# A change to a kernel

A Trainium2 kernel in raw Bass. Each change is traced through the code before it is run; then its result is given, and at the end why.

## The inputs

The reference program's inputs, by name, type and shape:

~~~text
x: float32 [8, 128, 256]
ctx_2048: float32 [8, 128, 256]
L0_xattn_Wi: float32 [768, 16]
L0_xattn_bi: float32 [16]
L0_xattn_Wf: float32 [768, 16]
L0_xattn_bf: float32 [16]
L0_xattn_ln_scale: float32 [256]
L0_ffn_w_gate: float32 [1024, 256]
L0_ffn_w_up: float32 [1024, 256]
L0_ffn_w_down: float32 [256, 1024]
~~~

## The kernel

This version passes the check below. Parts that the changes do not touch are left out, as marked.

~~~python
from contextlib import ExitStack
import numpy as np
import concourse.bass as bass
from concourse import mybir
P = 128
B, S, E, NH = 8, 128, 256, 16
DH = E // NH
I = 1024
NJ = 4
HG = NH // NJ
EC = E // P
IC = I // P
VW = 32
EPS_LN, EPS_M, EPS_Q = 1e-5, 1e-6, 1e-5
# ... lines 15 to 20 stand in the diff
F32 = mybir.dt.float32
BF16 = mybir.dt.bfloat16
def after(eng, sem, count):
# ... lines 24 to 30 stand in the diff
        def sem(name):
            return ctx.enter_context(nc.semaphore(name))
        bank = [ctx.enter_context(nc.psum_tensor(f"bank{i}", [P, 512], F32)) for i in range(4)]
        pair = [ctx.enter_context(nc.psum_tensor(f"pair{i}", [P, 1024], F32)) for i in range(2)]
        bank += [pair[0][:, 0:512], pair[0][:, 512:1024], pair[1][:, 0:512], pair[1][:, 512:1024]]
# ... lines 36 to 51 stand in the diff
        mv = sb("mv", [P, B, 2])
        veps = sb("veps", [P, B])
        rstd = sb("rstd", [P, B])
        qt = sb("qt", [P, EC, B, S])
        logits = sb("logits", [P, 2, HG, B, NJ])
        fabs = sb("fabs", [P, S])
# ... lines 58 to 64 left out
        mrow = sb("mrow", [P, S])
        parts = sb("parts", [P, 3, 2, S], BF16)
        rest = sb("rest", [P, 2, 2, S])
        enm = sb("enm", [P, HG, B, NJ])
        vsum = sb("vsum", [P, B * NH])
        vaug = sb("vaug", [P, B * NH, VW])
        glhs = sb("glhs", [15, B * NJ, S], BF16)
# ... lines 72 to 77 stand in the diff
        hout = sb("hout", [P, 2, NH, DH])
# ... lines 79 to 84 stand in the diff
        veps2 = sb("veps2", [P, 2])
        rstd2 = sb("rstd2", [P, 2])
        y = sb("y", [P, 2, E])
# ... lines 88 to 94 stand in the diff
        wsum = sb("wsum", [P, 3])
        wmean = sb("wmean", [P, 3])
        wthr = sb("wthr", [P, 2, 3])
        gsc = sb("gsc", [P, B])
        usc = sb("usc", [P, B])
        xqt = sb("xqt", [P, B, EC, P], BF16)
        sg = wf[0].rearrange("p (u n) -> p u n", u=2)
        hqi = wf[1][:, 0:512].bitcast(BF16)
        hqt = wf[1][:, 512:1024].bitcast(BF16)
        inter = qt[:, 0, :, :].rearrange("p b s -> p (b s)")
        bf1 = cmat[:, 0:2, :].rearrange("p a n -> p (a n)")
        bf2 = cmat[:, 2:4, :].rearrange("p a n -> p (a n)")
        it = dt_[:, 0:2, :].rearrange("p a n -> p (a n)")
# ... lines 108 to 115 stand in the diff
        zero_ok = sem("zero_ok")
        identb_ok = sem("identb_ok")
        indb_ok = sem("indb_ok")
        wkv_ok = sem("wkv_ok")
# ... lines 120 to 122 left out
        rstd_ok = sem("rstd_ok")
        xn_ok = sem("xn_ok")
# ... lines 125 to 130 stand in the diff
        fexp_ok = sem("fexp_ok")
# ... lines 132 to 134 left out
        mrowt_ok = sem("mrowt_ok")
# ... lines 136 to 138 left out
        parts_out = sem("parts_out")
        rows_in = sem("rows_in")
        vsum_ok = sem("vsum_ok")
        vaug_ok = sem("vaug_ok")
        wabs_ok = sem("wabs_ok")
        wtot_ok = sem("wtot_ok")
        wmean_ok = sem("wmean_ok")
        wthr_ok = sem("wthr_ok")
# ... lines 147 to 149 left out
        expo_ok = sem("expo_ok")
        exp_ok = sem("exp_ok")
        mask_ok = sem("mask_ok")
        qk_ok = sem("qk_ok")
        c_ok = sem("c_ok")
# ... lines 155 to 167 left out
        hout_ok = sem("hout_ok")
        hln_ok = sem("hln_ok")
        x1_ok = sem("x1_ok")
# ... lines 171 to 177 left out
        yrec_ok = sem("yrec_ok")
# ... lines 179 to 186 stand in the diff
        inter_ok = sem("inter_ok")
        bf1_ok = sem("bf1_ok")
        bf2_ok = sem("bf2_ok")
        itp_ok = sem("itp_ok")
        it_ok = sem("it_ok")
        had_ok = sem("had_ok")
# ... lines 193 to 195 left out
        hk_ok = sem("hk_ok")
        hq_ok = sem("hq_ok")
        hqi_ok = sem("hqi_ok")
# ... lines 199 to 206 left out
        qk_bank = bank[0:4]
        expo_bank = bank[4:6]
# ... lines 209 to 222 stand in the diff
            sp.wait_ge(indb_ok, 1)
            for h in range(HG):
# ... lines 225 to 242 stand in the diff
            for u in range(2):
# ... lines 244 to 283 stand in the diff
                nc.scalar.copy(hts[:, :], pvt[:, :]).then_inc(hts_ok, 1)
            def square(b):
# ... lines 286 to 332 stand in the diff
            nc.gpsimd.memset(mhalf[:, :], -0.5).then_inc(pool_const, 1)
            for n in range(2):
                sl = slice(4 * n, 4 * n + 4)
# ... lines 336 to 339 left out
                pool.wait_ge(pool_const, 2)
                nc.gpsimd.tensor_tensor(rstd[:, sl], veps[:, sl], mhalf[:, 0:4], ALU.pow).then_inc(rstd_ok, 1)
            nc.gpsimd.memset(glhs[:, :, :], 1.0).then_inc(pool_const, 1)
            nc.gpsimd.memset(vaug[:, :, DH:VW], 0.0).then_inc(zero_ok, 1)
            pool.wait_ge(zero_ok, 1)
            nc.gpsimd.memset(vaug[:, :, DH:DH + 1], 1.0).then_inc(pool_const, 1)
            pool.wait_ge(vsum_ok, 2)
            nc.gpsimd.tensor_tensor(vaug[:, :, 0:DH], v[:, :, :],
# ... lines 348 to 355 stand in the diff
                u = b % 2
# ... lines 357 to 362 stand in the diff
                nc.gpsimd.tensor_tensor(small[:, u, 6, sl], small[:, u, 5, sl], mhalf[:, sl], ALU.pow
                                        ).then_inc(hrs_ok, 1)
                if half == 1:
# ... lines 366 to 419 stand in the diff
                for c in range(EC):
# ... lines 421 to 452 stand in the diff
                after(pe, hts_ok, b)
                for h in range(HG):
                    last = nc.tensor.matmul(pvt[VW * h:VW * h + VW, S * j:S * j + S],
                                            vaug[:, NH * b + HG * j + h, :], cmat[:, j, S * h:S * h + S],
                                            start=True, stop=True)
                last.then_inc(pv_ok, 1)
# ... lines 459 to 484 stand in the diff
                    after(pe, hqt_ok, b - 1)
                else:
                    after(pe, outb_ok, b - 1)
                for k in range(4 * half, 4 * half + 4):
                    last = nc.tensor.transpose(tr2[:, P * k:P * k + P], bf2[:, P * k:P * k + P], ident[:, :])
                last.then_inc(itp_ok, 1)
# ... lines 491 to 497 stand in the diff
                for hf in range(2):
                    for c in range(EC):
                        last = nc.tensor.matmul(banks[hf][:, :], xqt[:, b, c, :],
                                                wq[n][:, I * c + 512 * hf:I * c + 512 * hf + 512],
                                                start=(c == 0), stop=(c == EC - 1))
                last.then_inc(gate_ok if n == 0 else up_ok, 1)
            def hadamard(b):
                pe.wait_ge(it_ok, 2 * (b + 1))
# ... lines 506 to 510 left out
                last.then_inc(had_ok, 1)
            def ints_transposed(b):
                pe.wait_ge(hqi_ok, b + 1)
                pe.wait_ge(it_ok, 2 * min(b + 2, B) - (1 if b + 1 < B else 0))
# ... lines 515 to 517 left out
                last.then_inc(hqtp_ok, 1)
            def down(b):
                pe.wait_ge(hqt_ok, b + 1)
                pe.wait_ge(it_ok, 2 * min(b + 2, B))
                for k in range(IC):
                    last = nc.tensor.matmul(tr2[:, 512:512 + E], hqt[:, P * k:P * k + P],
                                            wq[2][:, E * k:E * k + E], start=(k == 0), stop=(k == IC - 1))
                last.then_inc(down_ok, 1)
# ... lines 526 to 545 stand in the diff
        @block.vector
        def _(dve):
            for n in range(2):
# ... lines 549 to 551 left out
                for b in range(4 * n, 4 * n + 4):
# ... lines 553 to 563 stand in the diff
                    chunked = xn[:, b, :].rearrange("p (c j r) -> p j c r", j=NJ, c=EC)
# ... lines 565 to 580 stand in the diff
                                    ).then_inc(gate_step, 1)
# ... lines 582 to 585 left out
            dve.wait_ge(pool_const, 1)
# ... lines 587 to 595 left out
            nc.vector.tensor_scalar(gm[:, 1, :], mrun[:, :], -1.0, None, ALU.mult).then_inc(gate_step, 1)
            nc.vector.tensor_tensor(mrow[:, :], mrun[:, :], fcum[:, :], ALU.add).then_inc(mrow_ok, 1)
            dve.wait_ge(gate_step, 6)
            for n in range(3):
                cur = gm[:, :, :] if n == 0 else rest[:, n - 1, :, :]
                nc.vector.tensor_copy(parts[:, n, :, :], cur).then_inc(parts_ok, 1)
                if n < 2:
                    dve.wait_ge(parts_ok, n + 1)
# ... lines 604 to 616 stand in the diff
                                        ).then_inc(wneg_ok, 1)
                dve.wait_ge(wneg_ok, n + 1)
                nc.vector.scalar_tensor_tensor(out=wq[n][:, :], in0=wf[n][:, :], scalar=wthr[:, 0, n:n + 1],
                                               in1=wneg[:, :], op0=ALU.is_gt, op1=ALU.subtract
# ... lines 621 to 629 stand in the diff
                if b == 0:
                    dve.wait_ge(enm_ok, 1)
                dve.wait_ge(hsq_ok, b + 1)
                after(dve, hfac_ok, b - 1)
# ... lines 634 to 640 left out
                nc.vector.tensor_tensor(sm[:, 0, :], nat[:, :, DH], sm[:, 0, :], ALU.max).then_inc(den_ok, 1)
# ... lines 642 to 646 left out
                nc.vector.tensor_tensor(sm[:, 3, :], sm[:, 1, :], sm[:, 1, :], ALU.mult).then_inc(rden2_ok, 1)
                dve.wait_ge(rden2_ok, b + 1)
                dve.wait_ge(hvar_ok, b + 1)
                nc.vector.tensor_tensor(sm[:, 4, :], sm[:, 3, :], sm[:, 2, :], ALU.mult).then_inc(hvr_ok, 1)
# ... lines 651 to 661 stand in the diff
                nc.vector.bn_stats(stats2[:, u, :], x1[:, b, :]).then_inc(stats2_ok, 1)
                dve.wait_ge(stats2_ok, b + 1)
                nc.vector.bn_aggr(mv2[:, u, :], stats2[:, u, :]).then_inc(mv2_ok, 1)
                dve.wait_ge(mv2_ok, b + 1)
                nc.vector.tensor_scalar(y[:, u, :], x1[:, b, :], mv2[:, u, 0:1], None, ALU.subtract
                                        ).then_inc(y_ok, 1)
                dve.wait_ge(y_ok, b + 1)
                nc.vector.tensor_reduce(tiny[:, u, 0:1], y[:, u, :], AX.X, ALU.max, apply_absolute_value=True
                                        ).then_inc(ymax_ok, 1)
            def quantise_tokens(b):
                u = b % 2
                ti = tiny[:, u, :]
                dve.wait_ge(rstd2_ok, b + 1)
                dve.wait_ge(ymax_ok, b + 1)
                nc.vector.tensor_scalar(ti[:, 1:2], ti[:, 0:1], rstd2[:, u:u + 1], EPS_Q, ALU.mult, ALU.max
# ... lines 677 to 716 stand in the diff
                after(dve, bf1_ok, 2 * b)
                for hf in range(2):
                    last = nc.vector.tensor_tensor(inter[:, 512 * hf:512 * hf + 512], up2[hf][:, :],
                                                   sg[:, b % 2, 512 * hf:512 * hf + 512], ALU.mult)
                last.then_inc(inter_ok, 1)
            def butterflies(b):
                dve.wait_ge(inter_ok, b + 1)
                after(dve, bf2_ok, 2 * b)
                nc.vector.tensor_tensor(bf1[:, 0:512], inter[:, 0:512], inter[:, 512:I], ALU.add
                                        ).then_inc(bf1_ok, 1)
                nc.vector.tensor_tensor(bf1[:, 512:I], inter[:, 0:512], inter[:, 512:I], ALU.subtract
                                        ).then_inc(bf1_ok, 1)
                dve.wait_ge(bf1_ok, 2 * (b + 1))
                after(dve, itp_ok, 2 * b)
                s4 = bf1[:, :].rearrange("p (a m n) -> p m a n", a=2, m=2)
                d4 = bf2[:, :].rearrange("p (a m n) -> p m a n", a=2, m=2)
                nc.vector.tensor_tensor(d4[:, 0, :, :], s4[:, 0, :, :], s4[:, 1, :, :], ALU.add
                                        ).then_inc(bf2_ok, 1)
                nc.vector.tensor_tensor(d4[:, 1, :, :], s4[:, 0, :, :], s4[:, 1, :, :], ALU.subtract
                                        ).then_inc(bf2_ok, 1)
            def hidden_scale(b):
                u = b % 2
                ft = ftiny[:, u, :]
                dve.wait_ge(had_ok, b + 1)
# ... lines 741 to 750 left out
                nc.vector.tensor_scalar(ft[:, 3:4], ft[:, 2:3], usc[:, b:b + 1], QB, ALU.mult, ALU.mult
                                        ).then_inc(hk_ok, 1)
            def hidden_ints(b):
                dve.wait_ge(hq_ok, b + 1)
                after(dve, hqtp_ok, b)
                nc.vector.tensor_scalar(hqi[:, :], hq[:, :], MAGIC, QB - 1, ALU.subtract, ALU.min
                                        ).then_inc(hqi_ok, 1)
            def result(b):
                u = b % 2
                dve.wait_ge(down_ok, b + 1)
                after(dve, out_done[u], 16 * (b // 2))
# ... lines 762 to 769 stand in the diff
                    hidden_scale(i + 1)
# ... lines 771 to 774 left out
def kernel(**inputs):
# ... lines 776 to 778 left out
    rows = np.arange(E).reshape(NJ, EC, 32).transpose(1, 0, 2).reshape(EC, P)
    ctx_n = f["ctx_2048"]
    wif = np.concatenate([f["L0_xattn_Wi"], f["L0_xattn_Wf"]], axis=1).reshape(3, E, 2 * NH)
    i128 = np.arange(P)
    parity = (i128[:, None] & i128[None, :])
    bits = np.zeros_like(parity)
# ... lines 785 to 813 stand in the diff
~~~

## The check

Each version is built for the chip and then run in the instruction-level simulator with its race detector on. The run must end, and the outputs must be finite and agree with the reference within bounds. A version can fail by a data race, a semaphore race, a deadlock, NaN or inf, wrong values, a read of memory that it has not written, or a refusal by the build. The simulator fills memory that was never written with NaN and refuses most reads of bytes that still belong to an earlier tile.

## Change 1, to the kernel above

~~~diff
--- before.py
+++ after.py
@@ -15,6 +15,8 @@
 QB = 128.0
 MAGIC = 12582912.0
 LOWEST = -3.0e38
+FIRST = P + 6 * 2 * NH + 4
+SECOND = 4 * P + E + HG * S
 ALU = mybir.AluOpType
 ACT = mybir.ActivationFunctionType
 AX = mybir.AxisListType
@@ -24,7 +26,7 @@
     if isinstance(count, int) and count <= 0:
         return
     eng.wait_ge(sem, count)
-def build(nc, x_h, ctx_h, ctxt_h, wgate_h, bias_h, ln_h, wg_h, wu_h, wd_h, ident_h, had_h, ind_h, par_h, out_h, scratch):
+def build(nc, x_h, ctx_h, ctxt_h, first_h, second_h, wg_h, wu_h, wd_h, out_h, scratch):
     with ExitStack() as ctx:
         def sb(name, shape, dt=F32):
             return ctx.enter_context(nc.sbuf_tensor(name, shape, dt))
@@ -36,16 +38,18 @@
         x = sb("x", [P, B, E])
         v = sb("v", [P, B * NH, DH])
         ctxt = sb("ctxt", [P, EC, B, S])
-        wgate = sb("wgate", [P, 3 * EC, 2 * NH])
+        first = sb("first", [P, FIRST])
+        second = sb("second", [P, SECOND])
+        ident = first[:, 0:P]
+        wgate = first[:, P:P + 6 * 2 * NH].rearrange("p (c w) -> p c w", c=3 * EC)
+        bias = first[:, FIRST - 4:FIRST - 2]
+        par = first[:, FIRST - 2:FIRST]
+        had = second[:, 0:4 * P]
+        ln = second[:, 4 * P:4 * P + E]
+        ind = second[0:12, 4 * P + E:SECOND]
         wkv = sb("wkv", [P, EC, 2 * NH])
-        bias = sb("bias", [P, 2])
-        ln = sb("ln", [P, E])
-        ident = sb("ident", [P, P])
         identb = sb("identb", [P, P], BF16)
-        had = sb("had", [P, 4 * P])
-        ind = sb("ind", [12, HG * S])
         indb = sb("indb", [12, HG * S], BF16)
-        par = sb("par", [P, 2])
         ones = sb("ones", [P, P])
         mhalf = sb("mhalf", [P, NH])
         stats = sb("stats", [P, B, 6])
@@ -72,6 +76,8 @@
         grhs = sb("grhs", [15, HG, B * NJ, S], BF16)
         kr = sb("kr", [P, 2, 2, EC, S])
         dt_ = sb("dt", [P, NJ, HG * S])
+        dtiles = [dt_[:, j, :] for j in range(NJ)] + [v[:, 32 * j:32 * j + 32, :].rearrange("p h d -> p (h d)")
+                                                      for j in range(NJ)]
         cmat = sb("cmat", [P, NJ, HG * S])
         hsq = sb("hsq", [P, 2, NH, DH])
         small = sb("small", [P, 2, 8, NH])
@@ -79,6 +85,7 @@
         hln = sb("hln", [P, 2, E])
         x1 = sb("x1", [P, B, E])
         xn = x1
+        logit_rows = cmat[0:2 * NH, 0:2, :]
         hts = sb("hts", [P, HG * S])
         stats2 = sb("stats2", [P, 2, 6])
         mv2 = sb("mv2", [P, 2, 2])
@@ -88,7 +95,6 @@
         tiny = sb("tiny", [P, 2, 8])
         yq = sb("yq", [P, 2, E])
         xq = sb("xq", [P, B, E], BF16)
-        stok = sb("stok", [P, B])
         wf = [sb(f"wf{n}", [P, 2048]) for n in range(3)]
         wneg = sb("wneg", [P, 2048], BF16)
         wq = [sb(f"wq{n}", [P, 2048], BF16) for n in range(3)]
@@ -108,8 +114,8 @@
         hq = dt_[:, 2:4, :].rearrange("p a n -> p (a n)")
         ftiny = sb("ftiny", [P, 2, 6])
         outb = sb("outb", [P, 2, E])
-        const_in = sem("const_in")
-        wgate_in = sem("wgate_in")
+        first_in = sem("first_in")
+        second_in = sem("second_in")
         ctxt_in = sem("ctxt_in")
         v_in = sem("v_in")
         pool_const = sem("pool_const")
@@ -125,6 +131,8 @@
         qtp_ok = sem("qtp_ok")
         qt_ok = sem("qt_ok")
         logitp_ok = sem("logitp_ok")
+        logitr_ok = sem("logitr_ok")
+        logitn_ok = sem("logitn_ok")
         logit_ok = sem("logit_ok")
         gatep_ok = sem("gatep_ok")
         fabs_ok = sem("fabs_ok")
@@ -179,8 +187,7 @@
         yk_ok = sem("yk_ok")
         yq_ok = sem("yq_ok")
         xq_ok = sem("xq_ok")
-        xqt_in = sem("xqt_in")
-        tokscale_ok = sem("tokscale_ok")
+        xqt_in = [sem(f"xqt_in{b}") for b in range(B)]
         gate_ok = sem("gate_ok")
         up_ok = sem("up_ok")
         silu_ok = sem("silu_ok")
@@ -209,14 +216,14 @@
         pvt = bank[6]
         nat = bank[7].rearrange("p (h w) -> p h w", w=VW)
         gate2, up2 = bank[0:2], bank[2:4]
-        had2, tr2 = pair[0], pair[1]
+        tr2, had2 = pair[0], pair[1]
         groups = [(b, j) for b in range(B) for j in range(NJ)]
         NG = len(groups)
         @block.sync
         def _(sp):
             for n in range(2):
                 sp.dma_start(x[:, 4 * n:4 * n + 4, :], x_h[:, 4 * n:4 * n + 4, :]).then_inc(x_in[n], 16)
-            sp.dma_start(ctxt[:, :, :, :], ctxt_h).then_inc(ctxt_in, 16)
+            sp.dma_start(second[:, :], second_h).then_inc(second_in, 16)
             sp.dma_start(v[:, :, :], ctx_h).then_inc(v_in, 16)
             for n, w_h in enumerate((wg_h, wu_h, wd_h)):
                 sp.dma_start(wf[n][:, :], w_h).then_inc(wf_in[n], 16)
@@ -225,18 +232,16 @@
                 sp.dma_start(grhs[0:12, h, :, :], indb[:, S * h:S * h + S].rearrange("r (o s) -> r o s", o=1)
                              .to_broadcast([12, B * NJ, S])).then_inc(ind_in, 16)
             sp.wait_ge(parts_ok, 3)
-            for h in range(HG):
-                sp.dma_start(scratch[h].rearrange("n o g t -> g n o t"), parts[32 * h:32 * h + 32, :, :, :]
-                             ).then_inc(parts_out, 16)
-            sp.wait_ge(parts_out, 16 * HG)
+            sp.dma_start(scratch, parts[:, :, :, :]).then_inc(parts_out, 16)
+            sp.wait_ge(parts_out, 16)
             sp.wait_ge(pool_const, 3)
-            sp.dma_start(grhs[12:15, :, :, :].rearrange("n h g s -> n h (g s)"),
-                         scratch[:, :, 1, :, :].rearrange("h n g s -> n h (g s)")).then_inc(rows_in, 16)
-            sp.dma_start(glhs[0:12, :, :].rearrange("r g t -> r (g t)"),
-                         scratch[:, :, 0, :, :].rearrange("h n g t -> (h n) (g t)")).then_inc(rows_in, 16)
+            sp.dma_start(grhs[12:15, :, :, :].rearrange("n h g s -> n (h g) s"),
+                         scratch[:, :, 1, :].rearrange("p n s -> n p s")).then_inc(rows_in, 16)
+            sp.dma_start(glhs[0:4, :, :], scratch[:, 0, 0, :].rearrange("(h g) t -> h g t", h=HG)
+                         ).then_inc(rows_in, 16)
             for b in range(B):
                 sp.wait_ge(xq_ok, b + 1)
-                sp.dma_start_transpose(xqt[:, b, :, :], xq[:, b, :]).then_inc(xqt_in, 16)
+                sp.dma_start_transpose(xqt[:, b, :, :], xq[:, b, :]).then_inc(xqt_in[b], 16)
             for b in range(B):
                 sp.wait_ge(outb_ok, b + 1)
                 sp.dma_start(out_h[:, b, :], outb[:, b % 2, :]).then_inc(out_done[b % 2], 16)
@@ -244,40 +249,47 @@
                 sp.wait_ge(out_done[u], 16 * B // 2)
         @block.scalar
         def _(act):
-            act.dma_start(ident[:, :], ident_h).then_inc(const_in, 16)
-            act.dma_start(wgate[:, :, :], wgate_h).then_inc(wgate_in, 16)
-            for dst, src in ((par[:, :], par_h), (bias[:, :], bias_h), (ind[:, :], ind_h),
-                             (ln[:, :], ln_h.to_broadcast([P, E])), (had[:, :], had_h)):
-                act.dma_start(dst, src).then_inc(const_in, 16)
+            act.dma_start(first[:, :], first_h).then_inc(first_in, 16)
+            act.dma_start(ctxt[:, :, :, :], ctxt_h).then_inc(ctxt_in, 16)
             for b in range(B):
                 act.wait_ge(qtp_ok, b + 1)
                 nc.scalar.copy(qt[:, :, b, :], bank[4 + b % 2][:, 0:E].rearrange("p (c s) -> p c s", c=EC)
                                ).then_inc(qt_ok, 1)
             def masked_k(b):
                 if b == 0:
-                    act.wait_ge(const_in, 16 * 6)
+                    act.wait_ge(first_in, 16)
                     act.wait_ge(ctxt_in, 16)
                 after(act, qk_ok, NJ * (b - 1))
                 for e in range(2):
                     nc.scalar.activation(kr[:, b % 2, e, :, :], ctxt[:, :, b, :], ACT.Copy, scale=par[:, e:e + 1]
                                          ).then_inc(k_ok, 1)
+            for hf in range(2):
+                act.wait_ge(logitp_ok, hf + 1)
+                nc.scalar.copy(logit_rows[:, hf, :], bank[hf][0:2 * NH, :]).then_inc(logitr_ok, 1)
             masked_k(0)
-            masked_k(1)
             act.wait_ge(gatep_ok, 1)
-            nc.scalar.activation(fabs[:, :], bank[1][:, 0:S], ACT.Abs, bias=bias[:, 1:2]).then_inc(fabs_ok, 1)
+            nc.scalar.activation(fabs[:, :], bank[3][:, 0:S], ACT.Abs, bias=bias[:, 1:2]).then_inc(fabs_ok, 1)
             act.wait_ge(fabs_ok, 1)
             nc.scalar.activation(fexp[:, :], fabs[:, :], ACT.Exp, scale=-1.0).then_inc(fexp_ok, 1)
             act.wait_ge(fexp_ok, 1)
             nc.scalar.activation(fln[:, :], fexp[:, :], ACT.Ln, bias=1.0).then_inc(fln_ok, 1)
             act.wait_ge(mrowt_ok, 1)
-            nc.scalar.activation(enm[:, :, :, :].rearrange("p h b j -> p (h b j)"), bank[3][:, 0:P], ACT.Exp,
+            nc.scalar.activation(enm[:, :, :, :].rearrange("p h b j -> p (h b j)"), bank[1][:, 0:P], ACT.Exp,
                                  scale=-1.0).then_inc(enm_ok, 1)
+            masked_k(1)
             for n in range(3):
                 act.wait_ge(wf_in[n], 16)
                 if n > 0:
                     act.wait_ge(wabs_ok, n)
                 nc.scalar.activation(wneg[:, :], wf[n][:, :], ACT.Abs, accum_out=wsum[:, n:n + 1]
                                      ).then_inc(wabs_ok, 1)
+                if n == 0:
+                    act.wait_ge(parts_out, 16)
+                    act.wait_ge(pool_const, 3)
+                    for k in range(1, 3):
+                        act.dma_start(glhs[HG * k:HG * k + HG, :, :],
+                                      scratch[:, k, 0, :].rearrange("(h g) t -> h g t", h=HG)
+                                      ).then_inc(rows_in, 16)
             def evacuate(b):
                 act.wait_ge(pv_ok, NJ * (b + 1))
                 after(act, nat_ok, b)
@@ -286,47 +298,49 @@
                 act.wait_ge(nat_ok, b + 1)
                 after(act, hvar_ok, b - 1)
                 nc.scalar.activation(hsq[:, b % 2, :, :], nat[:, :, 0:DH], ACT.Square).then_inc(hsq_ok, 1)
-            for n in range(NG + 4):
-                if n < NG:
-                    b, j = groups[n]
+            def exps(b):
+                for j in range(NJ):
+                    n = NJ * b + j
                     act.wait_ge(expo_ok, n + 1)
-                    after(act, c_ok, n - NJ + 1)
-                    nc.scalar.activation(dt_[:, j, :], expo_bank[n % 2][:, :], ACT.Exp).then_inc(exp_ok, 1)
-                    if j == 2 and 0 < b < B - 1:
-                        masked_k(b + 1)
-                if n % NJ == 3 and n >= NJ:
-                    evacuate(n // NJ - 1)
-                if n % NJ == 1 and n >= 2 * NJ:
-                    square(n // NJ - 2)
-            square(B - 1)
-            act.wait_ge(tokscale_ok, 2)
-            for i in range(-2, B):
+                    after(act, c_ok, n - 2 * NJ + 1)
+                    nc.scalar.activation(dtiles[n % (2 * NJ)], expo_bank[n % 2][:, :], ACT.Exp).then_inc(exp_ok, 1)
+            exps(0)
+            for b in range(B + 1):
+                if b >= 1:
+                    square(b - 1)
+                if b + 1 < B:
+                    exps(b + 1)
+                if b + 2 < B:
+                    masked_k(b + 2)
+                if b < B:
+                    evacuate(b)
+            def silu(b):
+                act.wait_ge(gate_ok, b + 1)
+                after(act, inter_ok, b - 1)
+                for hf in range(2):
+                    nc.scalar.activation(sg[:, b % 2, 512 * hf:512 * hf + 512], gate2[hf][:, :], ACT.Silu,
+                                         scale=gsc[:, b:b + 1]).then_inc(silu_ok, 1)
+            def channels(b, half):
+                act.wait_ge(itp_ok, 2 * b + 1 + half)
+                after(act, had_ok, b)
+                nc.scalar.copy(it[:, 512 * half:512 * half + 512], tr2[:, 512 * half:512 * half + 512]
+                               ).then_inc(it_ok, 1)
+            for i in range(-3, B):
                 if 0 <= i + 1 < B:
-                    b = i + 1
-                    act.wait_ge(itp_ok, 2 * b + 1)
-                    after(act, had_ok, b)
-                    nc.scalar.copy(it[:, 0:512], tr2[:, 0:512]).then_inc(it_ok, 1)
-                if i + 2 < B:
-                    b = i + 2
-                    act.wait_ge(gate_ok, b + 1)
-                    after(act, inter_ok, b - 1)
-                    for hf in range(2):
-                        nc.scalar.activation(sg[:, b % 2, 512 * hf:512 * hf + 512], gate2[hf][:, :], ACT.Silu,
-                                             scale=gsc[:, b:b + 1]).then_inc(silu_ok, 1)
+                    channels(i + 1, 0)
+                if i >= 0:
+                    act.wait_ge(hk_ok, i + 1)
+                    after(act, hqi_ok, i)
+                    nc.scalar.activation(hq[:, :], had2[:, :], ACT.Copy, bias=MAGIC, scale=ftiny[:, i % 2, 3:4]
+                                         ).then_inc(hq_ok, 1)
                 if 0 <= i + 1 < B:
-                    b = i + 1
-                    act.wait_ge(itp_ok, 2 * b + 2)
-                    nc.scalar.copy(it[:, 512:I], tr2[:, 512:I]).then_inc(it_ok, 1)
+                    channels(i + 1, 1)
                 if i >= 0:
                     act.wait_ge(hqtp_ok, i + 1)
                     after(act, down_ok, i)
                     nc.scalar.copy(hqt[:, :], tr2.bitcast(BF16)[:, 0:I]).then_inc(hqt_ok, 1)
-                if 0 <= i + 1 < B:
-                    b = i + 1
-                    act.wait_ge(hk_ok, b + 1)
-                    after(act, hqi_ok, b)
-                    nc.scalar.activation(hq[:, :], had2[:, :], ACT.Copy, bias=MAGIC, scale=ftiny[:, b % 2, 3:4]
-                                         ).then_inc(hq_ok, 1)
+                if i + 3 < B:
+                    silu(i + 3)
         @block.gpsimd
         def _(pool):
             nc.gpsimd.memset(ones[:, :], 1.0).then_inc(pool_const, 1)
@@ -348,8 +362,9 @@
                                     vsum[:, :].rearrange("p (h o) -> p h o", o=1).to_broadcast([P, B * NH, DH]),
                                     ALU.add).then_inc(vaug_ok, 1)
             def select(b, j):
-                pool.wait_ge(exp_ok, NJ * b + j + 1)
-                d = dt_[:, j, :].rearrange("p (h s) -> p h s", h=HG)
+                n = NJ * b + j
+                pool.wait_ge(exp_ok, n + 1)
+                d = dtiles[n % (2 * NJ)].rearrange("p (h s) -> p h s", h=HG)
                 nc.gpsimd.affine_select(out=d, in_=d, compare_op=ALU.is_ge, fill=0.0, base=0,
                                         pattern=[[0, HG], [1, S]], channel_multiplier=-1).then_inc(mask_ok, 1)
             def head_factor(b, half):
@@ -357,6 +372,7 @@
                 sl = slice(8 * half, 8 * half + 8)
                 if half == 0:
                     pool.wait_ge(hvr_ok, b + 1)
+                    after(pool, hout_ok, b - 1)
                     nc.gpsimd.tensor_scalar(small[:, u, 5, :], small[:, u, 4, :], 1.0 / DH, EPS_M, ALU.mult,
                                             ALU.add).then_inc(hve_ok, 1)
                     pool.wait_ge(hve_ok, b + 1)
@@ -366,54 +382,27 @@
                     pool.wait_ge(hrs_ok, 2 * b + 2)
                     nc.gpsimd.tensor_tensor(small[:, u, 7, :], small[:, u, 6, :], small[:, u, 1, :], ALU.mult
                                             ).then_inc(hfac_ok, 1)
-            def scaled(b):
-                u = b % 2
-                pool.wait_ge(hout_ok, b + 1)
-                after(pool, x1_ok, b - 1)
-                nc.gpsimd.tensor_tensor(hln[:, u, :], hout[:, u, :, :].rearrange("p h d -> p (h d)"), ln[:, :],
-                                        ALU.mult).then_inc(hln_ok, 1)
             def rstd_ffn(b):
                 u = b % 2
                 pool.wait_ge(mv2_ok, b + 1)
-                after(pool, yk_ok, 2 * (b - 1))
+                after(pool, yk_ok, 3 * (b - 1))
                 nc.gpsimd.tensor_scalar(veps2[:, u:u + 1], mv2[:, u, 1:2], EPS_LN, 1.0, ALU.add, ALU.mult
                                         ).then_inc(veps2_ok, 1)
                 pool.wait_ge(veps2_ok, b + 1)
                 nc.gpsimd.tensor_tensor(rstd2[:, u:u + 1], veps2[:, u:u + 1], mhalf[:, 0:1], ALU.pow
                                         ).then_inc(rstd2_ok, 1)
-            pool.wait_ge(const_in, 16 * 6)
-            for b in range(B + 3):
-                if b < B:
-                    select(b, 0)
-                if 0 <= b - 2 < B:
-                    head_factor(b - 2, 0)
-                if b < B:
-                    select(b, 1)
-                if 0 <= b - 2 < B:
-                    head_factor(b - 2, 1)
-                if b < B:
-                    select(b, 2)
-                if 0 <= b - 3:
-                    rstd_ffn(b - 3)
-                if b < B:
-                    select(b, 3)
-                if 0 <= b - 2 < B:
-                    scaled(b - 2)
+            for b in range(-1, B + 2):
+                if b + 1 < B:
+                    for j in range(NJ):
+                        select(b + 1, j)
+                if 0 <= b - 1 < B:
+                    head_factor(b - 1, 0)
+                    head_factor(b - 1, 1)
+                if 0 <= b - 2:
+                    rstd_ffn(b - 2)
         @block.tensor
         def _(pe):
-            pe.wait_ge(const_in, 16 * 6)
-            pe.wait_ge(wkv_ok, 1)
-            pe.wait_ge(ctxt_in, 16)
-            logit_bank = bank[0].rearrange("p (b w) -> p b w", b=16)[:, 0:B, :]
-            def logits_of(b):
-                pe.wait_ge(qt_ok, b + 1)
-                for c in range(EC):
-                    nc.tensor.matmul(logit_bank[:, b, :], ctxt[:, c, b, :], wkv[:, c, :], start=(c == 0),
-                                     stop=False)
-                for c in range(EC):
-                    last = nc.tensor.matmul(logit_bank[:, b, :], qt[:, c, b, :], wgate[:, c, :], start=False,
-                                            stop=(c == EC - 1))
-                last.then_inc(logitp_ok, 1)
+            pe.wait_ge(first_in, 16)
             for b in range(B):
                 pe.wait_ge(xn_ok, b + 1)
                 after(pe, qt_ok, b - 1)
@@ -421,32 +410,44 @@
                     last = nc.tensor.transpose(bank[4 + b % 2][:, P * c:P * c + P], xn[:, b, P * c:P * c + P],
                                                ident[:, :])
                 last.then_inc(qtp_ok, 1)
-                if b > 0:
-                    logits_of(b - 1)
-            logits_of(B - 1)
+            pe.wait_ge(wkv_ok, 1)
+            pe.wait_ge(ctxt_in, 16)
+            for hf in range(2):
+                for c in range(EC):
+                    nc.tensor.matmul(bank[hf][0:2 * NH, :], wkv[:, c, :], ctxt[:, c, 4 * hf:4 * hf + 4, :],
+                                     start=(c == 0), stop=False)
+                pe.wait_ge(qt_ok, 4 * hf + 4)
+                for c in range(EC):
+                    last = nc.tensor.matmul(bank[hf][0:2 * NH, :], wgate[:, c, :], qt[:, c, 4 * hf:4 * hf + 4, :],
+                                            start=False, stop=(c == EC - 1))
+                last.then_inc(logitp_ok, 1)
+            for hf in range(2):
+                pe.wait_ge(logitr_ok, hf + 1)
+                for b in range(4):
+                    last = nc.tensor.transpose(bank[2][:, 2 * NH * (4 * hf + b):2 * NH * (4 * hf + b) + 2 * NH],
+                                               logit_rows[:, hf, S * b:S * b + S], ident[0:2 * NH, 0:2 * NH])
+            last.then_inc(logitn_ok, 1)
             pe.wait_ge(logit_ok, 2)
-            for n in range(2):
-                last = nc.tensor.transpose(bank[2 - n][:, 0:S],
+            for n, to in enumerate((bank[0], bank[3])):
+                last = nc.tensor.transpose(to[:, 0:S],
                                            logits[:, n, :, :, :].rearrange("p h b j -> p (h b j)"), ident[:, :])
             last.then_inc(gatep_ok, 1)
             pe.wait_ge(mrow_ok, 1)
-            nc.tensor.transpose(bank[3][:, 0:P], mrow[:, :], ident[:, :]).then_inc(mrowt_ok, 1)
-            pe.wait_ge(wabs_ok, 3)
-            pe.wait_ge(pool_const, 1)
-            nc.tensor.matmul(bank[7][:, 0:3], ones[:, :], wsum[:, :], start=True, stop=True).then_inc(wtot_ok, 1)
+            nc.tensor.transpose(bank[1][:, 0:P], mrow[:, :], ident[:, :]).then_inc(mrowt_ok, 1)
             def exponent(n):
                 after(pe, exp_ok, n - 1)
                 nc.tensor.matmul(expo_bank[n % 2][:, :], glhs[:, n, :], grhs[:, :, n, :], start=True, stop=True
                                  ).then_inc(expo_ok, 1)
-            def scores(b, j):
-                after(pe, c_ok, NJ * (b - 1) + j + 1)
+            def scores(b):
+                after(pe, c_ok, NJ * b)
                 pe.wait_ge(k_ok, 2 * (b + 1))
-                rows = slice(32 * j, 32 * j + 32)
                 for c in range(EC):
                     for e in range(2):
                         h = 2 * c + e
-                        last = nc.tensor.matmul(qk_bank[j][:, S * h:S * h + S], kr[rows, b % 2, e, c, :],
-                                                qt[rows, c, b, :], start=True, stop=True)
+                        for j in range(NJ):
+                            rows = slice(32 * j, 32 * j + 32)
+                            last = nc.tensor.matmul(qk_bank[j][:, S * h:S * h + S], kr[rows, b % 2, e, c, :],
+                                                    qt[rows, c, b, :], start=True, stop=True)
                 last.then_inc(qk_ok, 1)
             def values(b, j):
                 pe.wait_ge(c_ok, NJ * b + j + 1)
@@ -459,26 +460,32 @@
             def natural(b):
                 pe.wait_ge(hts_ok, b + 1)
                 after(pe, hout_ok, b)
+                if b == 0:
+                    pe.wait_ge(wmean_ok, 1)
                 for j in range(NJ):
                     last = nc.tensor.transpose(bank[7][:, P * j:P * j + P], hts[:, P * j:P * j + P], ident[:, :])
                 last.then_inc(nat_ok, 1)
-            pe.wait_ge(rows_in, 32)
+            pe.wait_ge(rows_in, 16 * 4)
             pe.wait_ge(ind_in, 16 * HG)
             pe.wait_ge(pool_const, 4)
             pe.wait_ge(enm_ok, 1)
-            pe.wait_ge(wmean_ok, 1)
-            pe.wait_ge(vaug_ok, 1)
-            exponent(0)
-            exponent(1)
-            for n in range(NG + 4):
-                if n + 2 < NG:
-                    exponent(n + 2)
-                if n < NG:
-                    scores(*groups[n])
-                if n % NJ == 3 and n >= NJ:
-                    natural(n // NJ - 1)
-                if 0 <= n - 2 < NG:
-                    values(*groups[n - 2])
+            for n in range(NJ):
+                exponent(n)
+            for b in range(B):
+                scores(b)
+                if b == 0:
+                    pe.wait_ge(wabs_ok, 3)
+                    nc.tensor.matmul(bank[7][:, 0:3], ones[:, :], wsum[:, :], start=True, stop=True
+                                     ).then_inc(wtot_ok, 1)
+                if b >= 1:
+                    natural(b - 1)
+                if b + 1 < B:
+                    for n in range(NJ * (b + 1), NJ * (b + 2)):
+                        exponent(n)
+                if b == 0:
+                    pe.wait_ge(vaug_ok, 1)
+                for j in range(NJ):
+                    values(b, j)
             def transposed(b, half):
                 if half == 0:
                     pe.wait_ge(bf2_ok, 2 * (b + 1))
@@ -491,7 +498,7 @@
             def project(b, n):
                 banks = gate2 if n == 0 else up2
                 if n == 0:
-                    pe.wait_ge(xqt_in, 16 * B)
+                    pe.wait_ge(xqt_in[b], 16)
                     after(pe, silu_ok, 2 * b)
                 else:
                     after(pe, inter_ok, b)
@@ -526,20 +533,22 @@
             pe.wait_ge(identb_ok, 1)
             pe.wait_ge(c_ok, NG)
             pe.wait_ge(exp_ok, NG)
-            pe.wait_ge(hout_ok, B)
             pe.wait_ge(wq_ok, 3)
-            for i in range(-2, B):
+            for i in range(-3, B):
                 if 0 <= i + 1 < B:
                     transposed(i + 1, 0)
-                if i + 2 < B:
-                    project(i + 2, 0)
+                if i + 3 < B:
+                    project(i + 3, 0)
+                    project(i + 3, 1)
+                if i == -3:
+                    natural(B - 1)
                 if 0 <= i + 1 < B:
                     transposed(i + 1, 1)
-                if i + 2 < B:
-                    project(i + 2, 1)
                 if i >= 0:
                     ints_transposed(i)
                 if 0 <= i + 1 < B:
+                    if i == -1:
+                        pe.wait_ge(hout_ok, B)
                     hadamard(i + 1)
                 if i >= 0:
                     down(i)
@@ -553,11 +562,9 @@
                     dve.wait_ge(stats_ok, b + 1)
                     nc.vector.bn_aggr(mv[:, b, :], stats[:, b, :]).then_inc(mv_ok, 1)
                 if n == 0:
-                    dve.wait_ge(wgate_in, 16)
+                    dve.wait_ge(first_in, 16)
                     nc.vector.tensor_tensor(wkv[:, :, :], wgate[:, EC:2 * EC, :], wgate[:, 2 * EC:3 * EC, :],
                                             ALU.add).then_inc(wkv_ok, 1)
-                    dve.wait_ge(const_in, 16 * 6)
-                    nc.vector.tensor_copy(indb[:, :], ind[:, :]).then_inc(indb_ok, 1)
                     nc.vector.tensor_copy(identb[:, :], ident[:, :]).then_inc(identb_ok, 1)
                 dve.wait_ge(rstd_ok, n + 1)
                 for b in range(4 * n, 4 * n + 4):
@@ -565,16 +572,18 @@
                     nc.vector.tensor_scalar(chunked, x[:, b, :].rearrange("p (j c r) -> p j c r", j=NJ, c=EC),
                                             mv[:, b, 0:1], rstd[:, b:b + 1], ALU.subtract, ALU.mult
                                             ).then_inc(xn_ok, 1)
+            dve.wait_ge(second_in, 16)
+            nc.vector.tensor_copy(indb[:, :], ind[:, :]).then_inc(indb_ok, 1)
             dve.wait_ge(v_in, 16)
             nc.vector.tensor_reduce(vsum[:, :], v[:, :, :], AX.X, ALU.add).then_inc(vsum_ok, 1)
             dve.wait_ge(vsum_ok, 1)
             nc.vector.tensor_scalar(vsum[:, :], vsum[:, :], -1.0 / DH, None, ALU.mult).then_inc(vsum_ok, 1)
-            dve.wait_ge(logitp_ok, B)
+            dve.wait_ge(logitn_ok, 1)
             for n in range(2):
                 nc.vector.tensor_copy(logits[:, 1 - n, :, :, :].rearrange("p h b j -> p b j h"),
-                                      bank[0].rearrange("p (b w) -> p b w", b=16)[:, 0:B, NH * (1 - n):NH * (2 - n)]
+                                      bank[2].rearrange("p (b w) -> p b w", b=16)[:, 0:B, NH * (1 - n):NH * (2 - n)]
                                       .rearrange("p b (j h) -> p b j h", h=HG)).then_inc(logit_ok, 1)
-            ig, fg = bank[2][:, 0:S], bank[1][:, 0:S]
+            ig, fg = bank[0][:, 0:S], bank[3][:, 0:S]
             dve.wait_ge(gatep_ok, 1)
             dve.wait_ge(fabs_ok, 1)
             nc.vector.tensor_scalar(fmin[:, :], fg, bias[:, 1:2], 0.0, ALU.add, ALU.min
@@ -604,13 +613,14 @@
                     nc.vector.tensor_tensor(rest[:, n, :, :], cur, parts[:, n, :, :], ALU.subtract
                                             ).then_inc(gate_step, 1)
                     dve.wait_ge(gate_step, 7 + n)
-            dve.wait_ge(wtot_ok, 1)
-            nc.vector.tensor_scalar(wmean[:, :], bank[7][:, 0:3], 1.0 / (E * I), EPS_Q, ALU.mult, ALU.max
-                                    ).then_inc(wmean_ok, 1)
-            dve.wait_ge(wmean_ok, 1)
-            nc.vector.tensor_scalar(wthr[:, 0, :], wmean[:, :], 0.5, None, ALU.mult).then_inc(wthr_ok, 1)
-            nc.vector.tensor_scalar(wthr[:, 1, :], wmean[:, :], -0.5, None, ALU.mult).then_inc(wthr_ok, 1)
-            dve.wait_ge(wthr_ok, 2)
+            def thresholds():
+                dve.wait_ge(wtot_ok, 1)
+                nc.vector.tensor_scalar(wmean[:, :], bank[7][:, 0:3], 1.0 / (E * I), EPS_Q, ALU.mult, ALU.max
+                                        ).then_inc(wmean_ok, 1)
+                dve.wait_ge(wmean_ok, 1)
+                nc.vector.tensor_scalar(wthr[:, 0, :], wmean[:, :], 0.5, None, ALU.mult).then_inc(wthr_ok, 1)
+                nc.vector.tensor_scalar(wthr[:, 1, :], wmean[:, :], -0.5, None, ALU.mult).then_inc(wthr_ok, 1)
+                dve.wait_ge(wthr_ok, 2)
             def quantise_weight(n):
                 after(dve, wq_ok, n)
                 nc.vector.tensor_scalar(wneg[:, :], wf[n][:, :], wthr[:, 1, n:n + 1], None, ALU.is_lt
@@ -621,9 +631,10 @@
                                                ).then_inc(wq_ok, 1)
             def weighted(b, j):
                 dve.wait_ge(mask_ok, NJ * b + j + 1)
-                dve.wait_ge(qk_ok, NJ * b + j + 1)
+                dve.wait_ge(qk_ok, b + 1)
                 after(dve, pv_ok, NJ * (b - 1) + j + 1)
-                nc.vector.tensor_tensor(cmat[:, j, :], qk_bank[j][:, :], dt_[:, j, :], ALU.mult).then_inc(c_ok, 1)
+                nc.vector.tensor_tensor(cmat[:, j, :], qk_bank[j][:, :], dtiles[(NJ * b + j) % (2 * NJ)],
+                                        ALU.mult).then_inc(c_ok, 1)
             def head_stats(b):
                 u = b % 2
                 sm = small[:, u, :, :]
@@ -651,11 +662,13 @@
             def head_out(b):
                 u = b % 2
                 dve.wait_ge(hfac_ok, b + 1)
-                after(dve, hln_ok, b - 1)
                 f = small[:, u, 7, :].rearrange("p (h o) -> p h o", o=1).to_broadcast([P, NH, DH])
                 nc.vector.tensor_tensor(hout[:, u, :, :], nat[:, :, 0:DH], f, ALU.mult).then_inc(hout_ok, 1)
             def ffn_stats(b):
                 u = b % 2
+                dve.wait_ge(hout_ok, b + 1)
+                nc.vector.tensor_tensor(hln[:, u, :], hout[:, u, :, :].rearrange("p h d -> p (h d)"), ln[:, :],
+                                        ALU.mult).then_inc(hln_ok, 1)
                 dve.wait_ge(hln_ok, b + 1)
                 nc.vector.tensor_tensor(x1[:, b, :], x[:, b, :], hln[:, u, :], ALU.add).then_inc(x1_ok, 1)
                 dve.wait_ge(x1_ok, b + 1)
@@ -677,40 +690,19 @@
                                         ).then_inc(yclip_ok, 1)
                 dve.wait_ge(yclip_ok, b + 1)
                 nc.vector.reciprocal(ti[:, 2:3], ti[:, 1:2]).then_inc(yrec_ok, 1)
-                nc.vector.tensor_scalar(stok[:, b:b + 1], ti[:, 1:2], 1.0 / QB, None, ALU.mult).then_inc(yk_ok, 1)
+                nc.vector.tensor_scalar(gsc[:, b:b + 1], ti[:, 1:2], wmean[:, 0:1], 1.0 / QB, ALU.mult, ALU.mult
+                                        ).then_inc(yk_ok, 1)
+                nc.vector.tensor_scalar(usc[:, b:b + 1], ti[:, 1:2], wmean[:, 1:2], 1.0 / (QB * 32.0), ALU.mult,
+                                        ALU.mult).then_inc(yk_ok, 1)
                 dve.wait_ge(yrec_ok, b + 1)
                 nc.vector.tensor_scalar(ti[:, 3:4], ti[:, 2:3], rstd2[:, u:u + 1], QB, ALU.mult, ALU.mult
                                         ).then_inc(yk_ok, 1)
-                dve.wait_ge(yk_ok, 2 * (b + 1))
+                dve.wait_ge(yk_ok, 3 * (b + 1))
                 nc.vector.tensor_scalar(yq[:, u, :], y[:, u, :], ti[:, 3:4], MAGIC, ALU.mult, ALU.add
                                         ).then_inc(yq_ok, 1)
                 dve.wait_ge(yq_ok, b + 1)
                 nc.vector.tensor_scalar(xq[:, b, :], yq[:, u, :], MAGIC, QB - 1, ALU.subtract, ALU.min
                                         ).then_inc(xq_ok, 1)
-            quantise_weight(0)
-            for b in range(B + 3):
-                if b < B:
-                    weighted(b, 0)
-                if 0 <= b - 3:
-                    ffn_stats(b - 3)
-                if b < B:
-                    weighted(b, 1)
-                    weighted(b, 2)
-                if 0 <= b - 2 < B:
-                    head_out(b - 2)
-                if b < B:
-                    weighted(b, 3)
-                if 0 <= b - 3:
-                    quantise_tokens(b - 3)
-                if 0 <= b - 1 < B:
-                    head_stats(b - 1)
-                if b in (0, 1):
-                    quantise_weight(b + 1)
-            dve.wait_ge(yk_ok, 2 * B)
-            nc.vector.tensor_scalar(gsc[:, :], stok[:, :], wmean[:, 0:1], None, ALU.mult).then_inc(tokscale_ok, 1)
-            nc.vector.tensor_scalar(usc[:, :], stok[:, :], wmean[:, 1:2], 1.0 / 32.0, ALU.mult, ALU.mult
-                                    ).then_inc(tokscale_ok, 1)
-            dve.wait_ge(tokscale_ok, 2)
             def product(b):
                 dve.wait_ge(silu_ok, 2 * (b + 1))
                 dve.wait_ge(up_ok, b + 1)
@@ -762,8 +754,33 @@
                 nc.vector.scalar_tensor_tensor(out=outb[:, u, :], in0=tr2[:, 512:512 + E],
                                                scalar=ftiny[:, u, 4:5], in1=x1[:, b, :], op0=ALU.mult,
                                                op1=ALU.add).then_inc(outb_ok, 1)
+            for b in range(B):
+                if 0 <= b - 2:
+                    head_out(b - 2)
+                for j in range(NJ):
+                    weighted(b, j)
+                if b == 0:
+                    thresholds()
+                if 0 <= b - 1:
+                    head_stats(b - 1)
+                if 0 <= b - 2:
+                    ffn_stats(b - 2)
+                if 0 <= b - 3:
+                    quantise_tokens(b - 3)
+                if b < 3:
+                    quantise_weight(b)
+            head_out(B - 2)
+            head_stats(B - 1)
+            ffn_stats(B - 2)
+            quantise_tokens(B - 3)
+            product(0)
+            head_out(B - 1)
+            ffn_stats(B - 1)
+            quantise_tokens(B - 2)
+            butterflies(0)
+            quantise_tokens(B - 1)
             for i in range(-2, B):
-                if i + 2 < B:
+                if 1 <= i + 2 < B:
                     product(i + 2)
                     butterflies(i + 2)
                 if 0 <= i + 1 < B:
@@ -785,29 +802,32 @@
     for n in range(7):
         bits ^= (parity >> n) & 1
     h128 = (1 - 2 * bits).astype(np.float32)
+    bias = np.stack([np.broadcast_to(f[k].reshape(NJ, HG).T[:, None, :], (HG, B, NJ)).reshape(P)
+                     for k in ("L0_xattn_bi", "L0_xattn_bf")], axis=1)
+    parity_of = np.stack([(i128 // DH) % 2 == 0, (i128 // DH) % 2 == 1], axis=1).astype(np.float32)
+    parity_of = parity_of / np.float32(np.sqrt(DH))
+    indicator = np.zeros((P, HG * S), np.float32)
+    indicator[0:3 * HG] = np.repeat(np.tile(np.eye(HG, dtype=np.float32), (3, 1)), S, axis=1)
     arrays = {
         "x_in_dram": f["x"].transpose(1, 0, 2),
         "ctx_in_dram": ctx_n.transpose(1, 0, 2).reshape(S, B * NH, DH),
         "ctxt_in_dram": ctx_n[:, :, rows].transpose(3, 2, 0, 1),
-        "wgate_in_dram": wif[:, rows, :].reshape(3 * EC, P, 2 * NH).transpose(1, 0, 2),
-        "bias_in_dram": np.stack([np.broadcast_to(f[k].reshape(NJ, HG).T[:, None, :], (HG, B, NJ)).reshape(P)
-                                  for k in ("L0_xattn_bi", "L0_xattn_bf")], axis=1),
-        "ln_in_dram": f["L0_xattn_ln_scale"].reshape(1, E),
+        "first_in_dram": np.concatenate([
+            np.eye(P, dtype=np.float32),
+            wif[:, rows, :].reshape(3 * EC, P, 2 * NH).transpose(1, 0, 2).reshape(P, 6 * 2 * NH),
+            bias, parity_of], axis=1),
+        "second_in_dram": np.concatenate([
+            h128, h128, h128, -h128, np.broadcast_to(f["L0_xattn_ln_scale"], (P, E)), indicator], axis=1),
         "wg_in_dram": f["L0_ffn_w_gate"].T.reshape(EC, P, I).transpose(1, 0, 2).reshape(P, EC * I),
         "wu_in_dram": f["L0_ffn_w_up"].T.reshape(EC, P, I).transpose(1, 0, 2).reshape(P, EC * I),
         "wd_in_dram": f["L0_ffn_w_down"].T.reshape(IC, P, E).transpose(1, 0, 2).reshape(P, IC * E),
-        "ident_in_dram": np.eye(P, dtype=np.float32),
-        "had_in_dram": np.concatenate([h128, h128, h128, -h128], axis=1),
-        "ind_in_dram": np.repeat(np.repeat(np.eye(HG, dtype=np.float32), 3, axis=0), S, axis=1),
-        "par_in_dram": np.stack([(i128 // DH) % 2 == 0, (i128 // DH) % 2 == 1], axis=1).astype(np.float32)
-        / np.float32(np.sqrt(DH)),
     }
     arrays = {k: np.ascontiguousarray(a) for k, a in arrays.items()}
     nc = bacc.Bacc("TRN2", target_bir_lowering=False, num_devices=1)
     args = [nc.dram_tensor(k, a.shape, mybir.dt.from_np(a.dtype), kind="ExternalInput").ap()
             for k, a in arrays.items()]
     out = nc.dram_tensor("out_dram", (S, B, E), F32, kind="ExternalOutput").ap()
-    scratch = nc.dram_tensor("parts_scratch", (HG, 3, 2, B * NJ, S), BF16, kind="Internal").ap()
+    scratch = nc.dram_tensor("parts_scratch", (P, 3, 2, S), BF16, kind="Internal").ap()
     build(nc, *args, out, scratch)
     r = run(nc, [arrays], core_ids=[0])
     return np.ascontiguousarray(r.results[0]["out_dram"].transpose(1, 0, 2))
~~~

### Trace

1. Hunks in order.
- Constants FIRST = 128+192+4 = 324 and SECOND = 512+256+512 = 1280; packed inputs `first`, `second` replace seven loads.
- `dtiles`: four slices of `dt_` plus four of `v`. `logit_rows` is a view of `cmat`. `stok` is dropped.
- Semaphores: first_in, second_in, logitr_ok, logitn_ok, xqt_in[b]; const_in, wgate_in and tokscale_ok go.
- `tr2, had2` swap pairs. SP loads, scratch stores and row loads change; two row loads move to ACT.
- ACT: logit copies, banks 3 and 1 for the gates, `exps(b)` per batch, `masked_k(b + 2)`, new FFN order.
- Pool: `select` by dtile, `scaled` removed, yk_ok counted by 3.
- PE: transposed logits, `scores(b)` for a whole batch, later waits for wabs_ok, wmean_ok and vaug_ok, new FFN order.
- DVE: `thresholds()`, `qk_ok` count `b + 1`, hln product, gsc/usc per token block, new order. Host: packing and scratch shape.

2. Are the packed views right? `first`: ident at 0:128, wgate at 128:320, bias at 320:322, par at 322:324. The host concatenates identity, 192 gate columns, bias and parity. `second` has had at 0:512, ln at 512:768, ind at 768:1280 on rows 0:12, all matching. Readers: DVE waits `first_in` before wkv and `second_in` before indb. PE waits `first_in` at its start, and ACT before par. had is reached by PE only after DVE work that follows `second_in`. This closes.

3. Do scratch rows agree? parts has partition 32h+g. `glhs[0:4]` receives part 0 as h; ACT fills rows 4:8 and 8:12 with parts 1 and 2. The indicator tiles eye(4) three times, so row 4n+h selects head h. `grhs[12:15]` reads n, p, s. rows_in gets 2 increments of 16 from SP and 2 from ACT, and PE waits for 64, the full total. The glhs memset is covered by `pool_const, 3` on both queues. Values and counts agree.

4. Early banks. Logits accumulate in bank[0] and bank[1], partitions 0:32, one group per bank, so one group's start cannot clear another's bits. ACT copies to cmat rows 0:32; transposes write bank[2]; DVE reads bank[2] after logitn_ok. Gate transposes go to bank[0] and bank[3] after logit_ok 2. mrow goes to bank[1] after mrow_ok, and PE waits `enm_ok` before scores. cmat is next written by `weighted`, behind logitn_ok on DVE. Clean.

5. Could the new scores order collide in PSUM? Row tile 32j always writes qk_bank[j], so different row tiles write different banks, which is what the Trainium skill's PSUM page asks. The batch waits for `c_ok, NJ * b`, so all four banks have been read.

6. What does `qk_ok` count now? `last.then_inc(qk_ok, 1)` stands outside the c, e and j loops. Before, scores(b, j) ran 32 times and gave 4 per batch. Now scores(b) runs 8 times and gives 1 per batch. Waiters: `weighted` was changed to `dve.wait_ge(qk_ok, b + 1)`, right. The other is in masked_k, a context line: `after(act, qk_ok, NJ * (b - 1))`. It still counts four per batch.

7. ACT by hand. masked_k(0) has count -4 and masked_k(1) count 0: no wait, k_ok reaches 4. exps(0) runs. Loop b=0: exps(1), then masked_k(2) waits for qk_ok >= 4. Then would come evacuate(0).
PE by hand: exponents 0..3; scores(0) needs k_ok 2 and gives qk_ok 1; exponents 4..7; values(0, j) give pv_ok 4. b=1: scores(1) needs c_ok 4 and k_ok 4 and gives qk_ok 2. Next natural(0) waits `hts_ok, 1`, which comes from evacuate(0), behind masked_k(2) on ACT. PE stops with qk_ok = 2.
Even past natural(0), scores(2) needs k_ok 6, which only masked_k(2) supplies; qk_ok 4 needs scores(3), which needs k_ok 8. So no schedule raises qk_ok to 4. DVE then stops too: weighted(1, j) can run on dtiles 4..7, but head_stats(0) waits hsq_ok 1 from square(0), later on ACT. The cycle is closed.

8. Is v free when exps(1) writes it? Pool's vaug product reads `v` and increments vaug_ok. ACT n=4 waits expo_ok 5 and `c_ok, -3`, so nothing. PE issues exponents 4..7 before `pe.wait_ge(vaug_ok, 1)`; pool_const 4 comes from a memset before the product, and exponent(4) waits only exp_ok 3. mask_ok follows the product on Pool but reaches DVE only, and ACT needs c_ok from n=8. In the printed lines no edge orders that Pool read before the ACT write into v. DVE's reduction of v is ordered through mrow_ok. In time the product waits only for vsum_ok 2, produced well before the gate chain, so the accesses probably lie far apart; a strict ordering detector could still name them. DVE lines between the gates are left out and might hold a wait.

9. Later places. Head tail: natural(7) waits hts_ok 8 and hout_ok 7; head_out(6) precedes head_stats(7) on DVE, so that order can run. yk_ok gives 3 per block, matching `3 * (b + 1)` and `3 * (b - 1)`. hadamard(0) writes banks 6 and 7 after `hout_ok, B`. transposed uses banks 4 and 5 after `exp_ok, NG`. xqt_in[b] has one DMA each. In the FFN, project(i+3, 1) waits inter_ok i+3 from product(i+2), whose inputs come one PE trip earlier. No further cycle shows, part of the final DVE loop being left out.

10. Weighing. The stale factor NJ in masked_k stops ACT at masked_k(2) on every schedule, and PE and DVE stop behind it. The unordered v reuse sits slightly earlier, in exps(1), and could be reported first, but the hang is certain. The forecast is a deadlock, with a data race on `v` as the alternative.

Verdict before the run: it deadlocks (chance of passing: 2 in 100).

### Result

The version failed with a data race.

~~~text
RaceCondition: Single-core race (core 0)
WRITE(v) without proper synchronization with prior op READ(v) which is Pool instruction #15, but this WRITE is only synchronized with Pool instructions through #14.
Prior Instruction I-446 :  PL TensorTensor wait:S[vsum_ok]>=2 out=[dt.float32@vaug_set:[[4096, 128], [32, 128], [1, 16]]] in=[dt.float32@v_set:[[2048, 128], [1, 2048]], dt.float32@vsum_set:[[128, 128], [1, 128], [0, 16]]] op=AluOpType.add  update:S[vaug_ok]++1
Current Instruction I-163 : ACT Activation wait:S[expo_ok]>=5 out=[dt.float32@v_set:[[2048, 128], [1, 512]]] in=[dt.float32@pair0_set:[[1024, 128], [1, 512]], 0, 1, 0] func=ActivationFunctionType.Exp  update:S[exp_ok]++1
~~~

## Trying a fix

Step 8 found this: Pool #15 is the vaug product reading `v`, and I-163 is `exps(1)`'s first write there (`expo_ok` 5). ACT must wait for `vaug_ok` before that write. Step 7's stale `NJ * (b - 1)` must become `b - 1`, or a hang follows.

~~~diff
--- before.py
+++ after.py
@@ -260,5 +260,5 @@
                     act.wait_ge(first_in, 16)
                     act.wait_ge(ctxt_in, 16)
-                after(act, qk_ok, NJ * (b - 1))
+                after(act, qk_ok, b - 1)
                 for e in range(2):
                     nc.scalar.activation(kr[:, b % 2, e, :, :], ctxt[:, :, b, :], ACT.Copy, scale=par[:, e:e + 1]
@@ -306,4 +306,5 @@
                     nc.scalar.activation(dtiles[n % (2 * NJ)], expo_bank[n % 2][:, :], ACT.Exp).then_inc(exp_ok, 1)
             exps(0)
+            act.wait_ge(vaug_ok, 1)
             for b in range(B + 1):
                 if b >= 1:
~~~

`vaug_ok` rises once, after Pool's read, which itself follows DVE's reduction through `vsum_ok` 2, so the wait orders both readers before the write. Pool needs nothing from `exps(1)` to get there. With `b - 1`, masked_k(2) needs only scores(0), and each kr buffer is still rewritten after its last reader. The remaining risk is a second fault in the FFN pipeline, partly in left-out lines; the traced order there closes, so passing is likely. Chance of passing: 80 in 100.

The patched version passed the check.

The run confirms that the two edits together pass the check; neither ran alone, so the hang from the `qk_ok` count is not proven by a run, and the patched version was not run on a chip. The `vaug_ok` wait cures the race: it holds `exps(1)`, and the ACT instructions behind it, until Pool's read is done. "the vaug product" is false: the operation is `ALU.add`. The forecast's "the traced order there closes" rests partly on left-out lines.

## Why change 1 failed

The rule, from the code and the message: a compute engine's write into reused memory that another engine has read needs a wait, or a chain of waits, that reaches each such reader's own completion. An earlier increment from the same engine does not do. In the kernel before the change the Exp of the exponent banks wrote only `dt_`, so that Exp never overwrote `v`.

On a chip the overview page of the Trainium skill calls unsynchronised access a real hazard. Whether ACT would ever overtake Pool here depends on timing that was not run. If it did, `vaug` would take wrong values.

The trace in hindsight. Step 8 found the exact pair and edges, though it calls the Pool addition (`ALU.add`) a product, then softened them: "the accesses probably lie far apart; a strict ordering detector could still name them". Step 10 then ranked the race as merely possible against a certain hang. Step 8's wording treats distance in time as if it could matter to the race detector. The missing edge is the same on every schedule, as the printed waits and the message show; the message also settles step 8's doubt about the left-out DVE lines. Step 7 itself put `exps(1)` before masked_k(2) on ACT, so the racing write is always issued before the hang can form.

The second fault, in steps 6 and 7, recounts correctly, but no run shows that hang. The patched version removes it by counting `b - 1`. The other counts (`rows_in` 64, `yk_ok` 3 per block, FIRST 324, SECOND 1280) hold.

To carry over. When a change reuses an input buffer as scratch, check that a wait, or a chain of waits, orders the new write after the completion of every earlier reader on another engine; an increment that comes before the read on that engine does not. Rank a missing edge by where the later of its two accesses is issued, since elapsed time does not close it.
